# A change to a kernel

A Trainium2 kernel in raw Bass. Each change is traced through the code before it is run; then its result is given, and at the end why.

## The inputs

The reference program's inputs, by name, type and shape:

~~~text
x: float32 [1, 2048, 256]
ctx_768: float32 [1, 1601, 192]
g_xattn: float32 [1]
g_ffn: float32 [1]
L0_xattn_Wq: float32 [256, 256]
L0_xattn_bq: float32 [256]
L0_xattn_Wk: float32 [192, 256]
L0_xattn_bk: float32 [256]
L0_xattn_Wv: float32 [192, 256]
L0_xattn_bv: float32 [256]
L0_xattn_Wo: float32 [256, 256]
L0_xattn_bo: float32 [256]
L0_ffn_router_W: float32 [2, 256, 6]
L0_ffn_router_b: float32 [2, 6]
L0_ffn_gate_bias: float32 [2, 6]
L0_ffn_exp_Wup: float32 [6, 256, 256]
L0_ffn_exp_bup: float32 [6, 256]
L0_ffn_exp_Wg: float32 [6, 256, 256]
L0_ffn_exp_bg: float32 [6, 256]
L0_ffn_exp_Wdown: float32 [6, 256, 256]
L0_ffn_exp_bdown: float32 [6, 256]
L0_ffn_share_Wup: float32 [256, 512]
L0_ffn_share_bup: float32 [512]
L0_ffn_share_Wg: float32 [256, 256]
L0_ffn_share_bg: float32 [256]
L0_ffn_share_Wdown: float32 [256, 256]
L0_ffn_share_bdown: float32 [256]
L0_ffn_norm_w: float32 [2, 256]
~~~

## The kernel

This version passes the check below. Parts that the changes do not touch are left out, as marked.

~~~python
from contextlib import ExitStack
import numpy as np
import concourse.bass as bass
from concourse import mybir
F32 = mybir.dt.float32
F32R = mybir.dt.float32r
ALU = mybir.AluOpType
ACT = mybir.ActivationFunctionType
AX = mybir.AxisListType
P = 128
D = 256
C = D // P
NTOK = 2048
TILES = NTOK // P
GROUP = 512
NG = NTOK // GROUP
TG = GROUP // P
DC = 192
DR = DC - P
A, B, E, A_LO = 0, 1, 2, 3
Y, Y_LO, YB, YE = 0, 1, 2, 3
PASSES = ((A, Y), (A, Y_LO), (A_LO, Y), (B, YB), (E, YE))
ONE_HI, ONE_LO = 64, 96
KEYS = 1601
KPAD = KEYS + 1
KB = (KEYS + P - 1) // P
KROWS = [min(P, KEYS - b * P) for b in range(KB)]
SB = [(0, 512), (512, 1024), (1024, 1536), (1536, KPAD)]
TGRP = [range(0, 4), range(4, 8), range(8, 12), range(12, 13)]
NE = 6
ROUNDS = 2
UNITS = 2 + NE
GROUPS = ROUNDS * NG
SCALE = 1.0 / float(np.sqrt(D // 8))
LN_EPS = 1e-5
RMS_EPS = 1e-6
WQ, WK, WV, WO = 0, C * D, C * D + C * 3 * P, C * D + 2 * C * 3 * P
WA = WO + C * D
NW = 22
WCHUNK = NW * 2 * D // TILES
BQ, BU = 0, 2
BG = BU + 2 * UNITS
BDN = BG + 2 * UNITS
NWC = BDN + 2
NCOL = NWC + 2 * GROUPS
R_RB = 0
R_GB = R_RB + NE * GROUPS
R_G = R_GB + NE * GROUPS
NROW = R_G + 2
W_HI, W_LO, W_HI2 = 0, 32, 64
R_HI = 96
def up_index(k):
    return k if k < 2 else 4 + 3 * (k - 2)
def gate_index(k):
    return 2 if k < 2 else 5 + 3 * (k - 2)
def down_index(k):
    return 3 if k < 2 else 6 + 3 * (k - 2)
def wait(eng, sem, value):
    if isinstance(value, int) and value <= 0:
        return
    eng.wait_ge(sem, value)
def build(nc, x, ctxT, w_att, b_o, w_ffn, cols, rows, w_router, b_down, out):
    with ExitStack() as ctx:
        base = nc.sbuf_base
        place = [(base + 31) // 32 * 32]
        def at(name, shape, dt, offset):
            return nc.alloc_sbuf_tensor_at(name, shape, dt, offset=offset)
        def sb(name, shape, dt=F32):
            size = 4 * int(np.prod(shape[1:]))
            t = at(name, shape, dt, place[0])
            place[0] += (size + 31) // 32 * 32
            return t
        sems = {}
        def sem(name):
            sems[name] = ctx.enter_context(nc.semaphore(name))
            return sems[name]
# ... lines 77 to 101 left out
        yk = sb("yk", [P, 4, KPAD], F32R)
# ... lines 103 to 126 left out
        y_raw = sb("y_raw", [P, 2, KPAD])
# ... lines 128 to 130 left out
        wa_raw = sb("wa_raw", [P, WA])
# ... lines 132 to 169 left out
        ps = ctx.enter_context(nc.psum_tensor("ps", [P, 8, 512], F32))
        ld_cols, ld_rows, ld_small, ld_bo = sem("ld_cols"), sem("ld_rows"), sem("ld_small"), sem("ld_bo")
        ld_wqk, ld_wvo = sem("ld_wqk"), sem("ld_wvo")
# ... lines 173 to 175 left out
        zeroed, const, tg_done, ones_done = sem("zeroed"), sem("const"), sem("tg_done"), sem("ones_done")
        wa_split_hi, wa_split_lo = sem("wa_split_hi"), sem("wa_split_lo")
        y_split_hi, y_split_lo = sem("y_split_hi"), sem("y_split_lo")
        wqk_mm, wqk_act, wqk_dve = sem("wqk_mm"), sem("wqk_act"), sem("wqk_dve")
        zb_mm, zb_dve, bq_hi, bq_lo = sem("zb_mm"), sem("zb_dve"), sem("bq_hi"), sem("bq_lo")
        wvo_mm, wvo_act, wvo_dve, wvo_sum, wvo_e = (sem(n) for n in ("wvo_mm", "wvo_act", "wvo_dve", "wvo_sum", "wvo_e"))
        ye_one, y_ones = sem("ye_one"), sem("y_ones")
        ln_st, ln_ag, ln_var, ln_rs, ln_done = sem("ln_st"), sem("ln_ag"), sem("ln_var"), sem("ln_rs"), sem("ln_done")
        lnT_mm, lnT_act, lnT_dve = sem("lnT_mm"), sem("lnT_act"), sem("lnT_dve")
        z_mm, z_act = sem("z_mm"), sem("z_act")
        v_mm, v_act, v_dve = sem("v_mm"), sem("v_act"), sem("v_dve")
        w_done, wh_act, wh_done = sem("w_done"), sem("wh_act"), sem("wh_done")
        zs_32, zs_hi, zs_lo = sem("zs_32"), sem("zs_hi"), sem("zs_lo")
        s_mm, s_max, s_neg, s_max4, s_exp = sem("s_mm"), sem("s_max"), sem("s_neg"), sem("s_max4"), sem("s_exp")
        t_mm, t_act, t_dve = sem("t_mm"), sem("t_act"), sem("t_dve")
        o_mm, o_inv, o_sc, o_x2, o_keep, o_bn, o_ag, o_var, o_rs, o_n = (sem(n) for n in (
            "o_mm", "o_inv", "o_sc", "o_x2", "o_keep", "o_bn", "o_ag", "o_var", "o_rs", "o_n"))
        n_mm, n_act = sem("n_mm"), sem("n_act")
# ... lines 194 to 204 left out
        def f(ap):
            return ap.bitcast(F32)
        SCORE = [0, 1, 2, 3]
        TBANK = [4, 5]
        OBANK, XBANK = 6, 7
        HB, GB, DB, BB, RB = [0, 1], [2, 3], [4, 5], 6, 7
# ... lines 211 to 214 left out
        V_AFTER = {1: range(0, 7), 2: range(7, KB)}
# ... lines 216 to 223 left out
        def bank_of(*job):
            return jobs.index(job) % 8
        def bank_free(eng, *job):
            before = jobs.index(job) - 8
            if before >= 0:
                kind, *which = jobs[before]
                eng.wait_ge(*freed[kind](*which))
        block = ctx.enter_context(nc.Block())
        @block.sync
        def _(sp):
            xt = x.rearrange("(t p) d -> p t d", p=P)
            def load_x(g):
                sp.dma_start(x2[:, TG * g:TG * g + TG, :], xt[:, TG * g:TG * g + TG, :]).then_inc(ld_x[g], 16)
            load_x(0)
            sp.dma_start(wa_raw[:, 0:WV], w_att[:, 0:WV]).then_inc(ld_wqk, 16)
            sp.dma_start(colp[:], cols).then_inc(ld_cols, 16)
            sp.dma_start(wa_raw[:, WV:WA], w_att[:, WV:WA]).then_inc(ld_wvo, 16)
            sp.dma_start(bo_rows[:], b_o).then_inc(ld_bo, 16)
            load_x(1)
            for b, (lo, hi) in enumerate(SB):
                hi = min(hi, KEYS)
                sp.dma_start(y_raw[:, :, lo:hi], ctxT[:, :, lo:hi]).then_inc(ld_y[b], 16)
            load_x(2)
            load_x(3)
            sp.dma_start(rowp[:], rows.broadcast_to([P, NROW])).then_inc(ld_rows, 16)
            sp.dma_start(wr_raw[:], w_router).then_inc(ld_small, 16)
            sp.wait_ge(zeroed, 1)
            for p0 in (W_HI, W_LO, W_HI2):
                sp.dma_start(bd_raw[p0:p0 + NE, :], b_down).then_inc(ld_small, 16)
            sp.dma_start(stage[:], w_ffn[:, 0:WCHUNK]).then_inc(ld_w, 16)
            with sp.Fori(1, TILES) as m:
                sp.wait_ge(w_done, m)
                sp.dma_start(stage[:], w_ffn[:, bass.ds(m * WCHUNK, WCHUNK)]).then_inc(ld_w, 16)
            ot = out.rearrange("(t p) d -> p t d", p=P)
            for g in range(NG):
                sp.wait_ge(f_dve, TG * (g + 1))
                sp.dma_start(ot[:, TG * g:TG * g + TG, :], x2[:, TG * g:TG * g + TG, :]).then_inc(out_done, 16)
            sp.wait_ge(out_done, 16 * NG)
        @block.gpsimd
        def _(pool):
            nc.gpsimd.memset(bd_raw[:], 0.0).then_inc(zeroed, 1)
            nc.gpsimd.memset(y_raw[:, :, KEYS:KPAD], 0.0).then_inc(zeroed, 1)
            nc.gpsimd.memset(ident[:], 0.0).then_inc(zeroed, 1)
            nc.gpsimd.memset(tri[:], 0.0).then_inc(zeroed, 1)
            nc.gpsimd.memset(wp[:], 0.0).then_inc(zeroed, 1)
            nc.gpsimd.memset(half[:], -0.5).then_inc(const, 1)
            pool.wait_ge(zeroed, 5)
            nc.gpsimd.affine_select(out=ident[:], in_=ident[:], compare_op=ALU.not_equal, fill=1.0,
                                    base=0, pattern=[[-1, P]], channel_multiplier=1).then_inc(const, 1)
            nc.gpsimd.affine_select(out=tri[:], in_=tri[:], compare_op=ALU.is_ge, fill=1.0,
                                    base=0, pattern=[[-1, NE], [1, NE]], channel_multiplier=0).then_inc(const, 1)
            def ln_root(g):
                pool.wait_ge(ln_var, g + 1)
                t = slice(TG * g, TG * g + TG)
                nc.gpsimd.tensor_tensor(rstd[:, t], var[:, t], half[:].broadcast_to([P, TG]), ALU.pow).then_inc(ln_rs, 1)
            pool.wait_ge(const, 2)
            nc.gpsimd.tensor_tensor(ones_col[:], ident[:, ONE_HI:ONE_HI + 1], ident[:, ONE_LO:ONE_LO + 1], ALU.add).then_inc(ye_one, 1)
            ln_root(0)
            pool.wait_ge(ye_one, 1)
            pool.wait_ge(ln_rs, 1)
            nc.gpsimd.tensor_copy(yk[DR:P, YE, :], ones_col[DR:P, :].broadcast_to([DR, KPAD])).then_inc(y_ones, 1)
            pool.wait_ge(y_ones, 1)
            for g in range(1, NG):
                ln_root(g)
            def attention_rstd(t):
                pool.wait_ge(o_var, t + 1)
                nc.gpsimd.tensor_tensor(rstd[:, bass.ds(t, 1)], var[:, bass.ds(t, 1)], half[:], ALU.pow).then_inc(o_rs, 1)
            def split_z(t):
                nc.gpsimd.tensor_copy(z32[:, A:B + 1, :], state[:, :, bass.ds(t * P, P)]).then_inc(zs_32, 1)
                nc.gpsimd.tensor_copy(z32[:, E, :], z_e[:, bass.ds(t * P, P)]).then_inc(zs_32, 1)
                pool.wait_ge(zs_32, 2 * t + 2)
                pool.wait_ge(zs_hi, 2 * t + 2)
                nc.gpsimd.tensor_tensor(zt[:, A_LO, :], z32[:, A, :], f(zt[:, A, :]), ALU.subtract).then_inc(zs_lo, 1)
                pool.wait_ge(zs_lo, 3 * t + 1)
                nc.gpsimd.tensor_tensor(zt[DR:P, B, :], z32[DR:P, B, :], f(zt[DR:P, B, :]), ALU.subtract).then_inc(zs_lo, 1)
                pool.wait_ge(zs_lo, 3 * t + 2)
                row = slice(ONE_LO, ONE_LO + 1)
                nc.gpsimd.tensor_tensor(zt[row, E, :], z32[row, E, :], f(zt[row, E, :]), ALU.subtract).then_inc(zs_lo, 1)
                pool.wait_ge(zs_lo, 3 * t + 3)
            pool.wait_ge(z_act, 3)
            split_z(0)
            pool.wait_ge(ld_small, 64)
            wr = "p u c e -> p (u c e)"
            nc.gpsimd.tensor_copy(wr_hi[:].rearrange(wr), wr_raw[:]).then_inc(wh_done, 1)
            nc.gpsimd.tensor_copy(bd_hi[:], bd_raw[:]).then_inc(wh_done, 1)
            pool.wait_ge(wh_done, 2)
            nc.gpsimd.tensor_tensor(wr_lo[:].rearrange(wr), wr_raw[:], f(wr_hi[:]).rearrange(wr), ALU.subtract).then_inc(const, 1)
            nc.gpsimd.tensor_copy(bd[0:W_HI2, :], f(bd_hi[0:W_HI2, :])).then_inc(const, 1)
            pool.wait_ge(const, 5)
            nc.gpsimd.tensor_tensor(bd[W_HI2:P, :], bd_raw[W_HI2:P, :], f(bd_hi[W_HI2:P, :]), ALU.subtract).then_inc(const, 1)
# ... lines 314 to 322 left out
            def split_input(u):
                lo = (u % NG) * GROUP
                pool.wait_ge(xs_act, u + 1)
                nc.gpsimd.tensor_tensor(xs_lo[:], state[:, :, bass.ds(lo, GROUP)], f(xs_hi[:]),
                                        ALU.subtract).then_inc(xs_pool, 1)
            def norm(u):
                for c in range(C):
                    pool.wait_ge(sqh_act, C * u + c + 1)
                    nc.gpsimd.tensor_tensor(sq_lo[:], sq[:], f(sq_hi[:]), ALU.subtract).then_inc(sq_pool, 1)
                pool.wait_ge(ms_dve, u + 1)
                nc.gpsimd.tensor_tensor(root[:], msum[:], half[:].broadcast_to([P, TG]), ALU.pow).then_inc(ms_pool, 1)
# ... lines 334 to 341 left out
        def _(act):
# ... lines 343 to 348 left out
            def ln_high(g):
                for c in range(C):
                    act.wait_ge(lnT_mm, C * g + c + 1)
                    nc.scalar.copy(ln_hi[:, g % 2, c, :], ps[:, bank_of("T", g, c), :]).then_inc(lnT_act, 1)
            def z_out(g):
                for part in (A, B, E):
                    act.wait_ge(z_mm, 3 * g + part + 1)
                    columns = slice(GROUP * g, GROUP * g + GROUP)
                    nc.scalar.activation(z_e[:, columns] if part == E else state[:, part, columns], ps[:, bank_of("z", g, part), :],
                                         ACT.Identity, bias=zbias[:, part:part + 1]).then_inc(z_act, 1)
            def y_high(b):
                lo, hi = SB[b]
                act.wait_ge(ld_y[b], 16)
                nc.scalar.copy(yk[:, Y, lo:hi], y_raw[:, 0, lo:hi]).then_inc(y_split_hi, 1)
                nc.scalar.copy(yk[:, YB, lo:hi], y_raw[:, 1, lo:hi]).then_inc(y_split_hi, 1)
            def z_high(t):
                wait(act, s_mm, 4 * t)
                wait(act, zs_lo, 3 * t)
                nc.scalar.copy(zt[:, A:B + 1, :], state[:, :, bass.ds(t * P, P)]).then_inc(zs_hi, 1)
                nc.scalar.copy(zt[:, E, :], z_e[:, bass.ds(t * P, P)]).then_inc(zs_hi, 1)
# ... lines 369 to 395 left out
            def exponent(t):
                act.wait_ge(s_neg, t + 1)
                wait(act, t_mm, 4 * t)
                nc.scalar.activation(prob[:, 0:KEYS], ps[:, 0:4, :].rearrange("p b n -> p (b n)")[:, 0:KEYS], ACT.Exp,
                                     bias=negm[:, 0:1], scale=SCALE,
                                     accum_out=rsum[:, bass.ds(t, 1)]).then_inc(s_exp, 1)
            def high_halves(t):
                for i, grp in enumerate(TGRP):
                    act.wait_ge(t_mm, 4 * t + i + 1)
                    n, k0 = len(grp) * P, grp[0] * P
                    rows = KROWS[grp[0]]
                    nc.scalar.copy(pT_hi[0:rows, k0:k0 + n], ps[0:rows, TBANK[i % 2], 0:n]).then_inc(t_act, 1)
            def to_state(t):
                act.wait_ge(n_mm, t + 1)
                nc.scalar.copy(state[:, :, bass.ds(t * P, P)],
                               ps[:, XBANK, 0:D].rearrange("p (c n) -> p c n", c=C)).then_inc(n_act, 1)
            def weights_high(t):
                act.wait_ge(ld_w, 16 * (t + 1))
                nc.scalar.copy(w_hi[:, bass.ds(t * WCHUNK, WCHUNK)], stage[:]).then_inc(wh_act, 1)
            act.wait_ge(v_dve, KB)
            act.wait_ge(z_act, 3 * NG)
            act.wait_ge(const, 6)
            exponent(0)
            z_high(1)
            high_halves(0)
            weights_high(0)
            exponent(1)
            z_high(2)
            with act.Fori(1, TILES - 2) as t:
                high_halves(t)
                to_state(t - 1)
                weights_high(t)
                exponent(t + 1)
                z_high(t + 2)
            high_halves(TILES - 2)
            to_state(TILES - 3)
            weights_high(TILES - 2)
            exponent(TILES - 1)
            high_halves(TILES - 1)
            weights_high(TILES - 1)
            to_state(TILES - 2)
            to_state(TILES - 1)
            def input_high(u):
                wait(act, u_mm, 2 * UNITS * u)
                wait(act, d_mm, (UNITS - 1) * (u - 1))
                nc.scalar.copy(xs_hi[:], state[:, :, bass.ds((u % NG) * GROUP, GROUP)]).then_inc(xs_act, 1)
            def after_up(u, k):
                for c in range(C):
                    n = 2 * UNITS * u + 2 * k + c
                    act.wait_ge(u_mm, n + 1)
                    wait(act, a_mul, n + 1 - 4)
                    wait(act, g_mm, 2 * UNITS * u + 2 * (k - 2) + 2)
                    bias = colp[:, BU + 2 * k + c:BU + 2 * k + c + 1]
                    nc.scalar.activation(h32[:, k % 2, c, :], ps[:, HB[c], :], ACT.Identity, bias=bias).then_inc(u_act, 1)
                    nc.scalar.activation(h_hi[:, k % 2, c, :], ps[:, HB[c], :], ACT.Identity, bias=bias).then_inc(u_act, 1)
            def after_gate(u, k):
                for c in range(C):
                    n = 2 * UNITS * u + 2 * k + c
                    act.wait_ge(g_mm, n + 1)
                    wait(act, a_mul, n + 1 - 2)
                    nc.scalar.activation(sg[:, c, :], ps[:, GB[c], :], ACT.Silu,
                                         bias=colp[:, BG + 2 * k + c:BG + 2 * k + c + 1]).then_inc(g_act, 1)
            def square(u, c):
                act.wait_ge(y_dve, C * u + c + 1)
                if c:
                    act.wait_ge(ss_mm, C * u + c)
                nc.scalar.activation(sq[:], state[:, c, bass.ds((u % NG) * GROUP, GROUP)], ACT.Square).then_inc(sq_act, 1)
                act.wait_ge(sq_act, C * u + c + 1)
                nc.scalar.copy(sq_hi[:], sq[:]).then_inc(sqh_act, 1)
            def root_transposed(u):
                act.wait_ge(rT_mm, u + 1)
                nc.scalar.copy(rT[:], ps[:, RB, :]).then_inc(rT_act, 1)
            def group(u, first=False, last=False):
                for k in range(UNITS):
                    if k < UNITS - 1:
                        after_up(u, k + 1)
                    elif not last:
                        after_up(u + 1, 0)
                    after_gate(u, k)
                    if k == 0:
                        act.wait_ge(r_tanh, 2 * u + 1)
                        nc.scalar.activation(rt_w[:], rt_w[:], ACT.Tanh, scale=0.5).then_inc(r_tanh, 1)
                    if k == 1:
                        act.wait_ge(wT_mm, u + 1)
                        wait(act, d_mm, 7 * u)
                        nc.scalar.copy(wT[:], ps[:, RB, :]).then_inc(wT_act, 1)
                    if k in (1, 2) and not first:
                        square(u - 1, k - 1)
                    if k == 6 and not first:
                        root_transposed(u - 1)
                    if k == UNITS - 2 and not last:
                        input_high(u + 1)
            act.wait_ge(o_mm, TILES)
            act.wait_ge(n_mm, TILES)
            act.wait_ge(w_done, TILES)
            input_high(0)
            after_up(0, 0)
            group(0, first=True)
            with act.Fori(1, GROUPS - 1) as u:
                group(u)
            group(GROUPS - 1, last=True)
            for c in range(C):
                square(GROUPS - 1, c)
            root_transposed(GROUPS - 1)
        @block.vector
        def _(dve):
# ... lines 502 to 509 left out
            def weights_low_att(parts):
                for n, part in parts:
                    dve.wait_ge(wa_split_hi, n + 1)
                    nc.vector.tensor_tensor(wa_lo[:, part], wa_raw[:, part], f(wa_hi[:, part]), ALU.subtract).then_inc(wa_split_lo, 1)
            weights_low_att(((0, slice(WQ, WK)), (1, slice(WK, WV))))
            def stats(g):
                dve.wait_ge(ld_x[g], 16)
                for t in range(TG * g, TG * g + TG):
                    nc.vector.bn_stats(bn6[:, t, :], x2[:, t, :]).then_inc(ln_st, 1)
                dve.wait_ge(ln_st, TG * (g + 1))
                for t in range(TG * g, TG * g + TG):
                    nc.vector.bn_aggr(mv[:, t, :], bn6[:, t, :]).then_inc(ln_ag, 1)
                dve.wait_ge(ln_ag, TG * (g + 1))
                nc.vector.tensor_scalar(var[:, TG * g:TG * g + TG], mv[:, TG * g:TG * g + TG, 1], LN_EPS, None,
                                        ALU.add).then_inc(ln_var, 1)
            def normalize(g):
                dve.wait_ge(ln_rs, g + 1)
                wait(dve, lnT_mm, C * g)
                for i in range(TG):
                    t = TG * g + i
                    nc.vector.tensor_scalar(ln_xn[:, i, :], x2[:, t, :], mv[:, t, 0:1], rstd[:, t:t + 1],
                                            ALU.subtract, ALU.mult).then_inc(ln_done, 1)
            def ln_low(g):
                for c in range(C):
                    dve.wait_ge(lnT_act, C * g + c + 1)
                    nc.vector.tensor_tensor(ln_lo[:, g % 2, c, :], ps[:, bank_of("T", g, c), :], f(ln_hi[:, g % 2, c, :]),
                                            ALU.subtract).then_inc(lnT_dve, 1)
            dve.wait_ge(ld_cols, 16)
            bq = colp[:, BQ:BQ + C].unsqueeze(2)
            nc.vector.tensor_copy(bq2[:, :, 0:1], bq).then_inc(bq_hi, 1)
            dve.wait_ge(bq_hi, 1)
            nc.vector.tensor_tensor(bq2[:, :, 1:2], bq, f(bq2[:, :, 0:1]), ALU.subtract).then_inc(bq_lo, 1)
            stats(0)
            for m in range(C):
                dve.wait_ge(wqk_act, m + 1)
                nc.vector.tensor_tensor(wqk_lo[:, m, :], ps[:, bank_of("wqk", m), 0:3 * P], f(wqk_hi[:, m, :]),
                                        ALU.subtract).then_inc(wqk_dve, 1)
            normalize(0)
            dve.wait_ge(zb_mm, 1)
# ... lines 549 to 552 left out
            ln_low(0)
            def y_low(b):
                lo, hi = SB[b]
                dve.wait_ge(y_split_hi, 2 * b + 1)
                nc.vector.tensor_tensor(yk[:, Y_LO, lo:hi], y_raw[:, 0, lo:hi], f(yk[:, Y, lo:hi]),
                                        ALU.subtract).then_inc(y_split_lo, 1)
                dve.wait_ge(y_split_hi, 2 * b + 2)
                nc.vector.tensor_tensor(yk[0:DR, YE, lo:hi], y_raw[0:DR, 1, lo:hi], f(yk[0:DR, YB, lo:hi]),
                                        ALU.subtract).then_inc(y_split_lo, 1)
            normalize(1)
            y_low(0)
            dve.wait_ge(wvo_act, 1)
            nc.vector.tensor_tensor(wvo[:, A_LO, :], ps[:, bank_of("wvo", A), 0:D], f(wvo[:, A, :]), ALU.subtract).then_inc(wvo_dve, 1)
            dve.wait_ge(wvo_act, 2)
            nc.vector.tensor_tensor(wvo[DR:P, B, :], ps[DR:P, bank_of("wvo", B), 0:D], f(wvo[DR:P, B, :]),
                                    ALU.subtract).then_inc(wvo_dve, 1)
            dve.wait_ge(wvo_mm, 3)
            dve.wait_ge(ld_bo, 16)
            nc.vector.tensor_tensor(vo[:], ps[:, bank_of("wvo", E), 0:D], bo_rows[:], ALU.add).then_inc(wvo_sum, 1)
            dve.wait_ge(wvo_sum, 1)
            nc.vector.tensor_copy(wvo[:, E, :], vo[:]).then_inc(wvo_e, 1)
            dve.wait_ge(wvo_e, 1)
            row = slice(ONE_LO, ONE_LO + 1)
            nc.vector.tensor_tensor(wvo[row, E, :], vo[row, :], f(wvo[row, E, :]), ALU.subtract).then_inc(wvo_dve, 1)
            ln_low(1)
            for b in range(1, len(SB)):
                y_low(b)
            stats(2)
            normalize(2)
            stats(3)
            for g in range(1, NG):
                if g > 1:
                    for b in V_AFTER.get(g - 1, ()):
                        r = KROWS[b]
                        dve.wait_ge(v_act, b + 1)
                        nc.vector.tensor_tensor(v_lo[0:r, b, :], ps[0:r, bank_of("V", b), 0:D], f(v_hi[0:r, b, :]),
                                                ALU.subtract).then_inc(v_dve, 1)
                if g + 1 < NG:
                    ln_low(g + 1)
                if g + 2 < NG:
                    normalize(g + 2)
            def weights_low(t):
                part = bass.ds(t * WCHUNK, WCHUNK)
                dve.wait_ge(wh_act, t + 1)
                nc.vector.tensor_tensor(w_lo[:, part], stage[:], f(w_hi[:, part]), ALU.subtract).then_inc(w_done, 1)
            def bank_max(t, b):
                lo, hi = SB[b]
                dve.wait_ge(s_mm, 4 * t + b + 1)
                nc.vector.tensor_reduce(bmax[:, b:b + 1], ps[:, SCORE[b], 0:min(hi, KEYS) - lo], AX.X,
                                        ALU.max).then_inc(s_max, 1)
            def neg_max(t):
                dve.wait_ge(s_max, 4 * t + 4)
                nc.vector.tensor_reduce(bmax[:, 0:1], bmax[:, 0:4], AX.X, ALU.max).then_inc(s_max4, 1)
                dve.wait_ge(s_max4, t + 1)
                nc.vector.tensor_scalar(negm[:], bmax[:, 0:1], -SCALE, None, ALU.mult).then_inc(s_neg, 1)
            def low_half(t, i):
                grp = TGRP[i]
                n, k0, rows = len(grp) * P, grp[0] * P, KROWS[grp[0]]
                dve.wait_ge(t_act, 4 * t + i + 1)
                nc.vector.tensor_tensor(pT_lo[0:rows, k0:k0 + n], ps[0:rows, TBANK[i % 2], 0:n],
                                        f(pT_hi[0:rows, k0:k0 + n]), ALU.subtract).then_inc(t_dve, 1)
            def residual(t):
                one = bass.ds(t, 1)
                dve.wait_ge(s_exp, t + 1)
                nc.vector.reciprocal(rinv[:, one], rsum[:, one]).then_inc(o_inv, 1)
                dve.wait_ge(o_inv, t + 1)
                nc.vector.tensor_tensor(rinv[:, one], rinv[:, one], tanh_g[:, 0:1], ALU.mult).then_inc(o_sc, 1)
                dve.wait_ge(o_sc, t + 1)
                dve.wait_ge(o_mm, t + 1)
                row = x2[:, one, :].rearrange("p a n -> p (a n)")
                nc.vector.scalar_tensor_tensor(out=o_row[:], in0=ps[:, OBANK, 0:D], scalar=rinv[:, one], in1=row,
                                               op0=ALU.mult, op1=ALU.add).then_inc(o_x2, 1)
                dve.wait_ge(o_x2, t + 1)
                nc.vector.bn_stats(bn6[:, 0, :], o_row[:]).then_inc(o_bn, 1)
                dve.wait_ge(o_bn, t + 1)
                nc.vector.tensor_scalar(row, o_row[:], 1.0, None, ALU.mult).then_inc(o_keep, 1)
                nc.vector.bn_aggr(mv[:, 0, :], bn6[:, 0, :]).then_inc(o_ag, 1)
                dve.wait_ge(o_ag, t + 1)
                nc.vector.tensor_scalar(var[:, one], mv[:, 0, 1:2], LN_EPS, None, ALU.add).then_inc(o_var, 1)
            def normed(t):
                one = bass.ds(t, 1)
                dve.wait_ge(o_rs, t + 1)
                nc.vector.tensor_scalar(o_row[:], o_row[:], mv[:, 0, 0:1],
                                        rstd[:, one], ALU.subtract, ALU.mult).then_inc(o_n, 1)
            dve.wait_ge(tg_done, 2)
            for b in range(4):
                bank_max(0, b)
            neg_max(0)
            def attention_tile(t, first=False, last=False):
                low_half(t, 0)
                if not first:
                    residual(t - 1)
                low_half(t, 1)
                if not last:
                    bank_max(t + 1, 0)
                low_half(t, 2)
                if not first:
                    normed(t - 1)
                low_half(t, 3)
                if not last:
                    for b in range(1, 4):
                        bank_max(t + 1, b)
                    neg_max(t + 1)
                weights_low(t)
            attention_tile(0, first=True)
            with dve.Fori(1, TILES - 1) as t:
                attention_tile(t)
            attention_tile(TILES - 1, last=True)
            residual(TILES - 1)
            normed(TILES - 1)
            def h_low(u, k):
                for c in range(C):
                    n = 2 * UNITS * u + 2 * k + c
                    dve.wait_ge(u_act, 2 * n + 2)
                    nc.vector.tensor_tensor(h_lo[:, k % 2, c, :], h32[:, k % 2, c, :], f(h_hi[:, k % 2, c, :]),
                                            ALU.subtract).then_inc(u_dve, 1)
            def activated(u, k):
                for c in range(C):
# ... lines 671 to 689 left out
            CHAIN = 12
            def route_a(u):
                step = [0]
                def link(instruction):
                    step[0] += 1
                    instruction.then_inc(r_chain, 1)
                    dve.wait_ge(r_chain, CHAIN * u + step[0])
                def per_tile(row):
                    return rowp[:, bass.ds(row + u * NE, NE)].unsqueeze(1).broadcast_to([P, TG, NE])
# ... lines 699 to 716 left out
            def route_b(u):
                dve.wait_ge(r_tanh, 2 * u + 2)
                nc.vector.tensor_scalar(rt_w[:], rt_w[:], 0.5, 0.5, ALU.mult, ALU.add).then_inc(r_chain, 1)
                dve.wait_ge(r_chain, CHAIN * u + CHAIN - 1)
                nc.vector.tensor_tensor(rt_w[:], rt_w[:], rt_c[:], ALU.mult).then_inc(r_chain, 1)
                dve.wait_ge(r_chain, CHAIN * u + CHAIN)
                nc.vector.tensor_copy(rt_h[:], rt_w[:]).then_inc(r_dve, 1)
                dve.wait_ge(r_dve, 2 * u + 2)
                nc.vector.tensor_copy(wp[:, :, W_HI:W_HI + NE], f(rt_h[:])).then_inc(r_ready, 1)
                nc.vector.tensor_copy(wp[:, :, W_HI2:W_HI2 + NE], f(rt_h[:])).then_inc(r_ready, 1)
                nc.vector.tensor_tensor(wp[:, :, W_LO:W_LO + NE], rt_w[:], f(rt_h[:]), ALU.subtract).then_inc(r_ready, 1)
            def group_columns(u):
                return bass.ds((u % NG) * GROUP, GROUP)
            def y_out(u):
                dve.wait_ge(d_mm, (UNITS - 1) * (u + 1))
                for c in range(C):
                    s = state[:, c, group_columns(u)]
                    nc.vector.scalar_tensor_tensor(out=s, in0=ps[:, DB[c], :], scalar=bdn2[:, c:c + 1], in1=s,
                                                   op0=ALU.add, op1=ALU.add).then_inc(y_dve, 1)
            def mean_square(u):
                dve.wait_ge(ss_mm, C * u + C)
                nc.vector.tensor_reduce(msum[:], ps[:, RB, 0:2 * TG * C].rearrange("p (c i n) -> p n i c", c=C, n=2)[:, 0, :, :],
                                        AX.X, ALU.add).then_inc(ms_sum, 1)
                dve.wait_ge(ms_sum, u + 1)
                nc.vector.tensor_scalar(msum[:], msum[:], 1.0 / D, RMS_EPS, ALU.mult, ALU.add).then_inc(ms_dve, 1)
            def root_halves(u):
                dve.wait_ge(ms_pool, u + 1)
                nc.vector.tensor_copy(root_h[:], root[:]).then_inc(rh_dve, 1)
                dve.wait_ge(rh_dve, u + 1)
                nc.vector.tensor_copy(wp[:, :, R_HI:R_HI + 1], f(root_h[:]).unsqueeze(2)).then_inc(rr_dve, 1)
                nc.vector.tensor_tensor(wp[:, :, R_HI + 1:R_HI + 2], root[:].unsqueeze(2), f(root_h[:]).unsqueeze(2),
                                        ALU.subtract).then_inc(rr_dve, 1)
            def rms(u):
                dve.wait_ge(rb_mm, u + 1)
                for c in range(C):
                    s = state[:, c, group_columns(u)]
                    nc.vector.scalar_tensor_tensor(out=s, in0=s, scalar=colp[:, bass.ds(NWC + c + u * C, 1)],
                                                   in1=ps[:, RB, :], op0=ALU.mult, op1=ALU.mult).then_inc(y_norm, 1)
            def group(u, first=False, last=False):
                for k in range(UNITS):
                    if k == 0:
                        route_a(u)
                    if k == UNITS - 1 and not first:
                        rms(u - 1)
                    if k < UNITS - 1:
                        h_low(u, k + 1)
                    elif not last:
                        h_low(u + 1, 0)
                    if k == 4 and not first:
                        mean_square(u - 1)
                    if k == 5 and not first:
                        root_halves(u - 1)
                    activated(u, k)
                    if k == 0:
                        route_b(u)
                        if not first:
                            y_out(u - 1)
            dve.wait_ge(o_mm, TILES)
            dve.wait_ge(w_done, TILES)
            dve.wait_ge(n_mm, TILES)
            h_low(0, 0)
            group(0, first=True)
            with dve.Fori(1, GROUPS - 1) as u:
                group(u)
            group(GROUPS - 1, last=True)
            y_out(GROUPS - 1)
# ... lines 783 to 790 left out
        def _(pe):
            def product(dst, terms):
                last = None
                n = 3 * len(terms)
                i = 0
                for wh, wl, xh, xl in terms:
                    for w, v in ((wh, xh), (wh, xl), (wl, xh)):
                        last = nc.tensor.matmul(dst, w, v, start=(i == 0), stop=(i == n - 1))
                        i += 1
                return last
            def halves(start, n):
                return wa_hi[:, start:start + n], wa_lo[:, start:start + n]
# ... lines 803 to 814 left out
            def x_transposes(g):
                pe.wait_ge(ln_done, TG * (g + 1))
                for c in range(C):
                    bank_free(pe, "T", g, c)
                    for i in range(TG):
                        m = nc.tensor.transpose(ps[:, bank_of("T", g, c), i * P:i * P + P], ln_xn[:, i, c * P:c * P + P], ident[:])
                    m.then_inc(lnT_mm, 1)
            x_transposes(0)
            pe.wait_ge(wa_split_lo, 4)
            for part in (A, B, E):
                bank_free(pe, "wvo", part)
                product(ps[:, bank_of("wvo", part), 0:D],
                        [halves(WV + c * 3 * P + part * P, P) + halves(WO + c * D, D) for c in range(C)]).then_inc(wvo_mm, 1)
            x_transposes(1)
            pe.wait_ge(wqk_dve, C)
            for g in range(NG):
# ... lines 831 to 833 left out
                    columns = slice(part * P, part * P + P)
                    product(ps[:, bank_of("z", g, part), :],
                            [(wqk_hi[:, c, columns], wqk_lo[:, c, columns], ln_hi[:, g % 2, c, :], ln_lo[:, g % 2, c, :])
                             for c in range(C)]).then_inc(z_mm, 1)
                for b in V_AFTER.get(g, ()):
                    if b == 0:
                        pe.wait_ge(y_split_lo, 2 * len(SB))
                        pe.wait_ge(y_ones, 1)
                        pe.wait_ge(wvo_dve, 3)
                    r = KROWS[b]
                    bank_free(pe, "V", b)
                    for n, (left, right) in enumerate(PASSES):
                        m = nc.tensor.matmul(ps[0:r, bank_of("V", b), 0:D], yk[:, right, b * P:b * P + r], wvo[:, left, :],
                                             start=(n == 0), stop=(n == len(PASSES) - 1))
                    m.then_inc(v_mm, 1)
                if g + 2 < NG:
                    x_transposes(g + 2)
            def scores(t, b):
                lo, hi = SB[b]
                if b == 0:
                    pe.wait_ge(zs_lo, 3 * (t + 1))
                    wait(pe, s_exp, t)
                for n, (left, right) in enumerate(PASSES):
                    m = nc.tensor.matmul(ps[:, SCORE[b], 0:hi - lo], zt[:, left, :], yk[:, right, lo:hi],
                                         start=(n == 0), stop=(n == len(PASSES) - 1))
                m.then_inc(s_mm, 1)
            def transposes(t, i):
                if i == 0:
                    pe.wait_ge(s_exp, t + 1)
                wait(pe, t_dve, 4 * t + i - 1)
                for n, kb in enumerate(TGRP[i]):
                    r = KROWS[kb]
                    m = nc.tensor.transpose(ps[0:r, TBANK[i % 2], n * P:n * P + P], prob[:, kb * P:kb * P + r], ident[:])
                m.then_inc(t_mm, 1)
            def values(t):
                wait(pe, o_x2, t)
                for i, grp in enumerate(TGRP):
                    pe.wait_ge(t_dve, 4 * t + i + 1)
                    for kb in grp:
                        r = KROWS[kb]
                        ph, pl = pT_hi[0:r, kb * P:kb * P + P], pT_lo[0:r, kb * P:kb * P + P]
                        for n, (p, v) in enumerate(((ph, v_hi), (ph, v_lo), (pl, v_hi))):
                            m = nc.tensor.matmul(ps[:, OBANK, 0:D], p, v[0:r, kb, :], start=(kb == 0 and n == 0),
                                                 stop=(kb == KB - 1 and n == 2))
                m.then_inc(o_mm, 1)
            def normed_transposes(t):
                pe.wait_ge(o_n, t + 1)
                for c in range(C):
                    m = nc.tensor.transpose(ps[:, XBANK, c * P:c * P + P], o_row[:, c * P:c * P + P], ident[:])
                m.then_inc(n_mm, 1)
            def attention_tile(t, first=False, last=False):
                transposes(t, 0)
                transposes(t, 1)
                if not last:
                    scores(t + 1, 0)
                transposes(t, 2)
                if not last:
                    scores(t + 1, 1)
                transposes(t, 3)
                if not last:
                    scores(t + 1, 2)
                if not first:
                    normed_transposes(t - 1)
                if not last:
                    scores(t + 1, 3)
                values(t)
            pe.wait_ge(v_dve, KB)
            pe.wait_ge(z_act, 3 * NG)
            for b in range(4):
                scores(0, b)
            attention_tile(0, first=True)
            with pe.Fori(1, TILES - 1) as t:
                attention_tile(t)
            attention_tile(TILES - 1, last=True)
            pe.wait_ge(n_act, TILES - 1)
            normed_transposes(TILES - 1)
            def w(m, c, e):
                start = (m * C + c) * D + e * P
                return w_hi[:, start:start + P], w_lo[:, start:start + P]
            def up(u, k):
                if k == 0:
                    pe.wait_ge(xs_pool, u + 1)
                for e in range(C):
                    n = 2 * UNITS * u + 2 * k + e
                    wait(pe, u_act, 2 * (n - 1))
                    product(ps[:, HB[e], :], [w(up_index(k), c, e) + (xs_hi[:, c, :], xs_lo[:, c, :])
                                              for c in range(C)]).then_inc(u_mm, 1)
            def gate(u, k):
                pe.wait_ge(u_dve, 2 * UNITS * u + 2 * k + 2)
                for e in range(C):
                    n = 2 * UNITS * u + 2 * k + e
                    wait(pe, g_act, n - 1)
                    product(ps[:, GB[e], :], [w(gate_index(k), c, e) + (h_hi[:, k % 2, c, :], h_lo[:, k % 2, c, :])
                                              for c in range(C)]).then_inc(g_mm, 1)
            def down(u, k):
                pe.wait_ge(a_split_lo, 2 * (UNITS - 1) * u + 2 * k)
                if k == 1:
                    wait(pe, y_dve, C * u)
                for e in range(C):
                    i = 0
# ... lines 934 to 941 left out
            def down_biases(u):
                pe.wait_ge(wT_act, u + 1)
                for e in range(C):
                    nc.tensor.matmul(ps[:, DB[e], :], bd[:, e * P:e * P + P], wT[:], start=False, stop=False)
            def expert_weights(u, k):
                pe.wait_ge(wT_act, u + 1)
                wait(pe, a_fin, 2 * (UNITS - 1) * u + 2 * (k - 1))
                nc.tensor.matmul(ps[:, BB, :], pick[:, k - 2, :], wT[:], start=True, stop=True).then_inc(b_mm, 1)
            def router_weights(u):
                pe.wait_ge(r_ready, 3 * u + 3)
                for i in range(TG):
                    m = nc.tensor.transpose(ps[:, RB, i * P:i * P + P], wp[:, i, :], ident[:])
                m.then_inc(wT_mm, 1)
            def squares(u, c):
                pe.wait_ge(sq_pool, C * u + c + 1)
                for i in range(TG):
                    col = 2 * (c * TG + i)
                    nc.tensor.matmul(ps[:, RB, col:col + 2], sq_hi[:, i * P:i * P + P], ones2[:], start=True, stop=False)
                    m = nc.tensor.matmul(ps[:, RB, col:col + 2], sq_lo[:, i * P:i * P + P], ones2[:], start=False, stop=True)
                m.then_inc(ss_mm, 1)
            def root_transposes(u):
                pe.wait_ge(rr_dve, 2 * u + 2)
                for i in range(TG):
                    m = nc.tensor.transpose(ps[:, RB, i * P:i * P + P], wp[:, i, :], ident[:])
                m.then_inc(rT_mm, 1)
            def root_broadcast(u):
                pe.wait_ge(rT_act, u + 1)
                nc.tensor.matmul(ps[:, RB, :], pick[:, NE, :], rT[:], start=True, stop=True).then_inc(rb_mm, 1)
            def group(u, first=False, last=False):
                for k in range(UNITS):
                    if k < UNITS - 1:
                        up(u, k + 1)
                    elif not last:
                        up(u + 1, 0)
                        router_gates(u + 1)
                    gate(u, k)
                    if k >= 2:
                        expert_weights(u, k)
                        down(u, k - 1)
                    if k == 0 and not first:
                        down(u - 1, UNITS - 1)
                    if k == 1:
                        router_weights(u)
                    if k == 2:
                        down_biases(u)
                        if not first:
                            squares(u - 1, 0)
                    if k == 3 and not first:
                        squares(u - 1, 1)
                    if k == 5 and not first:
                        root_transposes(u - 1)
                    if k == 6 and not first:
                        root_broadcast(u - 1)
            def router_gates(u):
                wait(pe, y_norm, C * (u - 1))
                for i in range(TG):
                    n = 0
                    for c in range(C):
                        xh, xl = xs_hi[:, c, i * P:i * P + P], xs_lo[:, c, i * P:i * P + P]
                        rh = wr_hi[:, bass.ds(u, 1), c, :].rearrange("p a e -> p (a e)")
                        rl = wr_lo[:, bass.ds(u, 1), c, :].rearrange("p a e -> p (a e)")
                        for a, b in ((xh, rh), (xh, rl), (xl, rh)):
                            m = nc.tensor.matmul(ps[:, RB, i * P:i * P + NE], a, b, start=(n == 0), stop=(n == 5))
                            n += 1
                m.then_inc(r_mm, 1)
            pe.wait_ge(w_done, TILES)
            pe.wait_ge(n_act, TILES)
            up(0, 0)
            router_gates(0)
            pe.wait_ge(ones_done, 2 + NE)
            group(0, first=True)
            with pe.Fori(1, GROUPS - 1) as u:
                group(u)
            group(GROUPS - 1, last=True)
# ... lines 1016 to 1021 left out
            for t in range(TILES):
                g = t // TG
                pe.wait_ge(y_norm, C * (NG + g + 1))
                wait(pe, f_dve, t - 7)
                for c in range(C):
                    m = nc.tensor.transpose(ps[:, t % 8, c * P:c * P + P], state[:, c, t * P:t * P + P], ident[:])
                m.then_inc(f_mm, 1)
def kernel(**inputs):
# ... lines 1030 to 1032 left out
    def rows_by_partition(w, p):
        k = w.shape[0] // p
        return w.reshape(k, p, w.shape[1]).transpose(1, 0, 2).reshape(p, k * w.shape[1])
    def columns(v):
        return v.reshape(-1, C, P).transpose(2, 0, 1).reshape(P, -1)
    y = a["ctx_768"][0].T
    ctxT = np.stack([y[:P], np.concatenate([y[P:], y[P:]])], axis=1)
    def parts(w, bias):
        e = np.zeros((D, P), w.dtype)
        e[:, :DR], e[:, ONE_HI], e[:, ONE_LO] = w[:, P:], bias, bias
        return np.concatenate([w[:, :P], w[:, P:], w[:, P:], e], axis=1)
    w_att = np.concatenate([rows_by_partition(w, P) for w in (
        a["L0_xattn_Wq"].T, parts(a["L0_xattn_Wk"].T, a["L0_xattn_bk"]), parts(a["L0_xattn_Wv"].T, a["L0_xattn_bv"]),
        a["L0_xattn_Wo"])], axis=1)
# ... lines 1047 to 1064 left out
    args = [nc.dram_tensor(k, v.shape, mybir.dt.from_np(v.dtype), kind="ExternalInput").ap() for k, v in arrays.items()]
    o = nc.dram_tensor("out", (NTOK, D), F32, kind="ExternalOutput").ap()
# ... lines 1067 to 1070 left out
~~~

## The check

Each version is built for the chip and then run in the instruction-level simulator with its race detector on. The run must end, and the outputs must be finite and agree with the reference within bounds. A version can fail by a data race, a semaphore race, a deadlock, NaN or inf, wrong values, a read of memory that it has not written, or a refusal by the build. The simulator fills memory that was never written with NaN and refuses most reads of bytes that still belong to an earlier tile. The race detector takes semaphore waits and drains, with what follows from them, as order. Queue order serves between TensorE's matmuls and transposes, except in the row-tile case below; on another engine it does not order a compute instruction's write after an earlier compute instruction's read, whatever the distance. It also counts as data races, when nothing orders them, two engines on one PSUM bank and 32-partition quadrant, reads included; two matmuls from different row tiles of one tiling mode into one bank and quadrant; and two Pool instructions in which different Q7 cores both read or both write the same 16 partitions, the cores being counted from each operand's start partition. A wait on an engine's compute instruction covers its earlier compute instructions. Most reads of SBUF or PSUM bytes last written under another tensor's name are refused, padding included.

## Change 1, to the kernel above

~~~diff
--- before.py
+++ after.py
@@ -179,7 +179,7 @@
         wqk_mm, wqk_act, wqk_dve = sem("wqk_mm"), sem("wqk_act"), sem("wqk_dve")
         zb_mm, zb_dve, bq_hi, bq_lo = sem("zb_mm"), sem("zb_dve"), sem("bq_hi"), sem("bq_lo")
         wvo_mm, wvo_act, wvo_dve, wvo_sum, wvo_e = (sem(n) for n in ("wvo_mm", "wvo_act", "wvo_dve", "wvo_sum", "wvo_e"))
-        ye_one, y_ones = sem("ye_one"), sem("y_ones")
+        ye_low, ye_one, y_ones = sem("ye_low"), sem("ye_one"), sem("y_ones")
         ln_st, ln_ag, ln_var, ln_rs, ln_done = sem("ln_st"), sem("ln_ag"), sem("ln_var"), sem("ln_rs"), sem("ln_done")
         lnT_mm, lnT_act, lnT_dve = sem("lnT_mm"), sem("lnT_act"), sem("lnT_dve")
         z_mm, z_act = sem("z_mm"), sem("z_act")
@@ -234,8 +234,8 @@
             xt = x.rearrange("(t p) d -> p t d", p=P)
             def load_x(g):
                 sp.dma_start(x2[:, TG * g:TG * g + TG, :], xt[:, TG * g:TG * g + TG, :]).then_inc(ld_x[g], 16)
+            sp.dma_start(wa_raw[:, 0:WV], w_att[:, 0:WV]).then_inc(ld_wqk, 16)
             load_x(0)
-            sp.dma_start(wa_raw[:, 0:WV], w_att[:, 0:WV]).then_inc(ld_wqk, 16)
             sp.dma_start(colp[:], cols).then_inc(ld_cols, 16)
             sp.dma_start(wa_raw[:, WV:WA], w_att[:, WV:WA]).then_inc(ld_wvo, 16)
             sp.dma_start(bo_rows[:], b_o).then_inc(ld_bo, 16)
@@ -285,6 +285,14 @@
             pool.wait_ge(y_ones, 1)
             for g in range(1, NG):
                 ln_root(g)
+                if g == 1:
+                    pool.wait_ge(ln_rs, 2)
+                    for b, (lo, hi) in enumerate(SB):
+                        pool.wait_ge(y_split_hi, 2 * b + 2)
+                        wait(pool, ye_low, b)
+                        nc.gpsimd.tensor_tensor(yk[0:DR, YE, lo:hi], y_raw[0:DR, 1, lo:hi], f(yk[0:DR, YB, lo:hi]),
+                                                ALU.subtract).then_inc(ye_low, 1)
+                    pool.wait_ge(ye_low, len(SB))
             def attention_rstd(t):
                 pool.wait_ge(o_var, t + 1)
                 nc.gpsimd.tensor_tensor(rstd[:, bass.ds(t, 1)], var[:, bass.ds(t, 1)], half[:], ALU.pow).then_inc(o_rs, 1)
@@ -419,22 +427,21 @@
             z_high(1)
             high_halves(0)
             weights_high(0)
+            z_high(2)
             exponent(1)
-            z_high(2)
             with act.Fori(1, TILES - 2) as t:
                 high_halves(t)
+                weights_high(t)
+                z_high(t + 2)
+                exponent(t + 1)
                 to_state(t - 1)
-                weights_high(t)
-                exponent(t + 1)
-                z_high(t + 2)
             high_halves(TILES - 2)
-            to_state(TILES - 3)
             weights_high(TILES - 2)
             exponent(TILES - 1)
+            to_state(TILES - 3)
             high_halves(TILES - 1)
             weights_high(TILES - 1)
             to_state(TILES - 2)
-            to_state(TILES - 1)
             def input_high(u):
                 wait(act, u_mm, 2 * UNITS * u)
                 wait(act, d_mm, (UNITS - 1) * (u - 1))
@@ -467,6 +474,8 @@
                 nc.scalar.copy(rT[:], ps[:, RB, :]).then_inc(rT_act, 1)
             def group(u, first=False, last=False):
                 for k in range(UNITS):
+                    if k == UNITS - 2 and not last:
+                        input_high(u + 1)
                     if k < UNITS - 1:
                         after_up(u, k + 1)
                     elif not last:
@@ -483,12 +492,10 @@
                         square(u - 1, k - 1)
                     if k == 6 and not first:
                         root_transposed(u - 1)
-                    if k == UNITS - 2 and not last:
-                        input_high(u + 1)
             act.wait_ge(o_mm, TILES)
-            act.wait_ge(n_mm, TILES)
             act.wait_ge(w_done, TILES)
             input_high(0)
+            to_state(TILES - 1)
             after_up(0, 0)
             group(0, first=True)
             with act.Fori(1, GROUPS - 1) as u:
@@ -556,9 +563,6 @@
                 dve.wait_ge(y_split_hi, 2 * b + 1)
                 nc.vector.tensor_tensor(yk[:, Y_LO, lo:hi], y_raw[:, 0, lo:hi], f(yk[:, Y, lo:hi]),
                                         ALU.subtract).then_inc(y_split_lo, 1)
-                dve.wait_ge(y_split_hi, 2 * b + 2)
-                nc.vector.tensor_tensor(yk[0:DR, YE, lo:hi], y_raw[0:DR, 1, lo:hi], f(yk[0:DR, YB, lo:hi]),
-                                        ALU.subtract).then_inc(y_split_lo, 1)
             normalize(1)
             y_low(0)
             dve.wait_ge(wvo_act, 1)
@@ -575,10 +579,10 @@
             row = slice(ONE_LO, ONE_LO + 1)
             nc.vector.tensor_tensor(wvo[row, E, :], vo[row, :], f(wvo[row, E, :]), ALU.subtract).then_inc(wvo_dve, 1)
             ln_low(1)
+            stats(2)
+            normalize(2)
             for b in range(1, len(SB)):
                 y_low(b)
-            stats(2)
-            normalize(2)
             stats(3)
             for g in range(1, NG):
                 if g > 1:
@@ -640,19 +644,19 @@
             neg_max(0)
             def attention_tile(t, first=False, last=False):
                 low_half(t, 0)
-                if not first:
-                    residual(t - 1)
                 low_half(t, 1)
                 if not last:
                     bank_max(t + 1, 0)
                 low_half(t, 2)
                 if not first:
-                    normed(t - 1)
+                    residual(t - 1)
                 low_half(t, 3)
                 if not last:
                     for b in range(1, 4):
                         bank_max(t + 1, b)
                     neg_max(t + 1)
+                if not first:
+                    normed(t - 1)
                 weights_low(t)
             attention_tile(0, first=True)
             with dve.Fori(1, TILES - 1) as t:
@@ -773,7 +777,6 @@
                             y_out(u - 1)
             dve.wait_ge(o_mm, TILES)
             dve.wait_ge(w_done, TILES)
-            dve.wait_ge(n_mm, TILES)
             h_low(0, 0)
             group(0, first=True)
             with dve.Fori(1, GROUPS - 1) as u:
@@ -837,7 +840,8 @@
                              for c in range(C)]).then_inc(z_mm, 1)
                 for b in V_AFTER.get(g, ()):
                     if b == 0:
-                        pe.wait_ge(y_split_lo, 2 * len(SB))
+                        pe.wait_ge(y_split_lo, len(SB))
+                        pe.wait_ge(ye_low, len(SB))
                         pe.wait_ge(y_ones, 1)
                         pe.wait_ge(wvo_dve, 3)
                     r = KROWS[b]
@@ -892,11 +896,10 @@
                 transposes(t, 3)
                 if not last:
                     scores(t + 1, 2)
+                    scores(t + 1, 3)
+                values(t)
                 if not first:
                     normed_transposes(t - 1)
-                if not last:
-                    scores(t + 1, 3)
-                values(t)
             pe.wait_ge(v_dve, KB)
             pe.wait_ge(z_act, 3 * NG)
             for b in range(4):
@@ -905,8 +908,6 @@
             with pe.Fori(1, TILES - 1) as t:
                 attention_tile(t)
             attention_tile(TILES - 1, last=True)
-            pe.wait_ge(n_act, TILES - 1)
-            normed_transposes(TILES - 1)
             def w(m, c, e):
                 start = (m * C + c) * D + e * P
                 return w_hi[:, start:start + P], w_lo[:, start:start + P]
@@ -1005,8 +1006,10 @@
                             n += 1
                 m.then_inc(r_mm, 1)
             pe.wait_ge(w_done, TILES)
+            up(0, 0)
+            pe.wait_ge(n_act, TILES - 1)
+            normed_transposes(TILES - 1)
             pe.wait_ge(n_act, TILES)
-            up(0, 0)
             router_gates(0)
             pe.wait_ge(ones_done, 2 + NE)
             group(0, first=True)
~~~

### Trace

1. The hunks, in order.
- `ye_low` is a new semaphore.
- SP: the `wa_raw[:, 0:WV]` load moves before `load_x(0)`.
- Pool: after `ln_root(1)` come four subtractions into `yk[0:DR, YE, lo:hi]`, counted by `ye_low`.
- ACT attention: `z_high(t + 2)` and `weights_high(t)` move before `exponent(t + 1)`, and `to_state(t - 1)` moves to the end of the trip. The tail changes likewise.
- ACT groups: `input_high(u + 1)` moves to the start of k = 6, `n_mm >= TILES` goes, and `to_state(15)` follows `input_high(0)`.
- DVE setup: the YE half of `y_low` goes with its wait, and `stats(2)`, `normalize(2)` move before `y_low(1..3)`.
- DVE attention: `residual(t - 1)` goes after `low_half(t, 2)`, `normed(t - 1)` after `neg_max(t + 1)`, and the later `n_mm` wait goes.
- PE: V waits on `y_split_lo` 4 and `ye_low` 4. `normed_transposes(t - 1)` moves after `values(t)`. `up(0, 0)` precedes `normed_transposes(15)`.

2. SP. The two loads write different tensors and keep their own semaphores, `ld_wqk` and `ld_x[0]`. Nothing counts them together, so this closes.

3. Are the new Pool operands legal and written? `yk` and `y_raw` are SBUF, on partitions 0 to 63. `pool.wait_ge(y_split_hi, 2 * b + 2)` covers ACT's copy into `YB`, and that copy follows `act.wait_ge(ld_y[b], 16)`. Column 1601 of `y_raw` was zeroed under `pool.wait_ge(zeroed, 5)`. The ones go to partitions 64 to 127 of `YE`, a disjoint area, and are waited on. PE's `ye_low` 4 precedes the first V matmul. The count of `y_split_lo` is now one per bank, 4 in all, and matches.

4. Can Pool's wait for `y_split_hi` 8 block setup? DVE's `normalize(2)` needs `ln_rs` 3, so `ln_root(2)`, so all four `y_high`. In the passing code DVE reached `normalize(2)` only after `y_low(3)`, which waited on `y_split_hi` 8. ACT's `y_high(3)` therefore never depended on `normalize(2)`. ACT's placement of it is among the omitted lines, but that dependence settles the question. `ln_var` 3 comes from `stats(2)`, ahead of `normalize(2)`. No cycle shows.

5. ACT's loop, trip t = 1: `high_halves(1)`, `weights_high(1)`, `z_high(3)`, `exponent(2)`, `to_state(0)`. `z_high(3)` waits on `s_mm` 12 and `zs_lo` 9. Here `s_mm` 12 is `scores(2, 3)`, in PE's tile 1, which `exponent(2)` needed anyway through `s_neg` 3. PE's tile 1 reaches those scores after transposes fed by `high_halves(1)`, already issued. `weights_high(1)` needs `w_done` 1, from DVE's tile 0. The order of Pool's attention loop is left out, so its part in any cycle cannot be checked here.

6. Bank 7 (`XBANK`): is `to_state(t - 2)`'s read finished before `normed_transposes(t - 1)` writes? It used to be covered by `s_exp`, since `exponent(t)` followed `to_state(t - 2)`; that is now reversed. In the new order `values(t)` waits on `t_dve` 4t + 4. That low half waited on `t_act` 4t + 4, issued by `high_halves(t)`, which follows `to_state(t - 2)` on ACT. A middle trip, t = 7: `t_dve` 32 covers `to_state(5)`. For t = 15, `t_dve` 64 covers `high_halves(15)`, after `to_state(13)`. Bank 7 closes.

7. Bank 6 (`OBANK`): `values(t)` waits on `o_x2` t, raised by `residual(t - 1)` in DVE's tile t. That residual needs `o_mm` t, from PE's tile t - 1, and `low_half(t, 2)`, whose transposes precede `values(t)`. No cycle shows among these two queues.

8. `o_row`: what keeps `residual(t)` from overwriting it while `normed_transposes(t - 1)` still reads? The old code put those transposes before `values(t)`, so `dve.wait_ge(o_mm, t + 1)` covered them. Now they follow the matmul that raises `o_mm`. In a middle trip `residual(t)` sits after `low_half(t + 1, 2)`. For t = 7 that half waits on `t_act` 35, hence `t_mm` 35, raised by `transposes(8, 2)`, which PE issues after `normed_transposes(6)`. TensorE matmuls complete in program order by the Trainium skill's tensor engine page, and the check accepts that queue order. The loop trips close.

9. The last trip has no following tile. PE's `attention_tile(15, last=True)` ends with `values(15)`, raising `o_mm` to 16, and then `normed_transposes(14)`. The latter waits on `o_n` 15 and reads `o_row` in two transposes, raising `n_mm` to 15. DVE's tile 15 ends with `normed(14)` and `weights_low(15)`. Then `residual(15)` waits on `s_exp` 16, `o_inv` 16, `o_sc` 16 and `o_mm` 16, and writes `out=o_row[:]`.

10. Does any of those waits reach `n_mm` 15? `s_exp` 16 comes from `exponent(15)`, before `to_state(13)`. `weights_low(15)` waits on `wh_act` 16. ACT's preceding instructions are `high_halves(15)` and `to_state(13)`, which needs only `n_mm` 14. `to_state(14)`, the first consumer of `n_mm` 15, comes after `weights_high(15)`. `o_mm` 16 is met by the last matmul of `values(15)`, ahead of the transposes. In the other direction, `normed_transposes(14)` waits only on `o_n` 15. The DVE write and the PE reads of `o_row` are therefore unordered, on every schedule.

11. The feed-forward start. `up(0, 0)` waits on `xs_pool` 1. ACT's `input_high(0)` follows `to_state(14)`, whose `n_mm` 15 comes before `up(0, 0)` on PE. `to_state(15)` then needs `n_mm` 16, after `up(0, 0)`, which does not need it. `router_gates(0)` writes bank 7 after `n_act` 16. DVE's removed `n_mm` wait is replaced by `u_act`, since `after_up(0, 0)` follows `to_state(15)`. Moving `input_high(u + 1)` before `after_up(u, 7)` changes only ACT's order: its wait `u_mm` 16(u + 1) would name all sixteen products of group u, including unit 7's.

12. Does that last point block? At k = 6 of group 0, `input_high(1)` waits on `u_mm` 16, reached by `up(0, 7)`, which PE issues at its own k = 6. In that call e = 0 has n = 14 and waits on `u_act` 26. ACT has then done units 0 to 6, 28 increments. e = 1 waits on `u_act` 28, also reached. So `u_mm` reaches 16 without `after_up(0, 7)`. The other wait is `d_mm` -7, skipped for u = 1. It closes, and it comes later than step 9 in any case.

13. Weighing. The setup and loop reorderings close on printed waits, with Pool's loop unseen. What remains is `o_row` at the end of attention: `residual(15)` on DVE may write it while `normed_transposes(14)` on PE reads it, and no semaphore joins them. This race is certain for a detector that follows waits. The forecast is a data race on SBUF.

Verdict before the run: it fails with a data race (chance of passing: 4 in 100).

### Result

The version failed with a data race.

~~~text
RaceCondition: Single-core race (core 0)
WRITE(o_row_80) without proper synchronization with prior op READ(o_row_80) which is PE instruction #1392, but this WRITE is only synchronized with PE instructions through #1391.
Prior Instruction I-2928 :  PE Matmult wait:S[o_n]>=15 out=[dt.float32@ps_set+3584:[[4096, 128], [1, 128]]] in=[dt.float32@ident_51_set:[[128, 128], [1, 128]], dt.float32@o_row_80_set:[[256, 128], [1, 128]]] start_tensor_calc=True stop_tensor_calc=True is_transpose=True tile_size=(128, 128) tile_position=(0, 0) 
Current Instruction I-1438 : DVE TensorScalarPtr wait:S[o_mm]>=16 out=[dt.float32@o_row_80_set:[[256, 128], [1, 256]]] in=[dt.float32@ps_set+3072:[[4096, 128], [1, 256]], dt.float32@rinv_66_set+15:[[16, 128], [1, 1]], dt.float32@x2_63_set+3840:[[4096, 128], [1, 256]]] op0=AluOpType.mult reverse0=False op1=AluOpType.add reverse1=False apply_transpose=False is_tensor_scalar_addr=False is_scalar_tensor_tensor=True is_tensor_tensor_scan=False negate_second_output=False  update:S[o_x2]++1
~~~

## Trying a fix

Steps 9 and 10 found this. The WRITE is `residual(15)` (`o_mm` 16); the READ, PE #1392, is a transpose of `normed_transposes(14)` (`o_n` 15), just past the #1391 that the write covers. The tail alone lacks a later tile, so `n_mm` 15 must be waited on there.

~~~diff
--- before.py
+++ after.py
@@ -663,4 +663,5 @@
                 attention_tile(t)
             attention_tile(TILES - 1, last=True)
+            dve.wait_ge(n_mm, TILES - 1)
             residual(TILES - 1)
             normed(TILES - 1)
~~~

`n_mm` 15 is raised by the second transpose of `normed_transposes(14)`, so both reads end before `residual(15)` writes. Those transposes need `o_n` 15, raised earlier by DVE in tile 15, so no cycle arises. The sixteenth increment needs `o_n` 16 and is therefore ordered after the new wait. The feed-forward start has not yet been judged by the run; Pool's left-out order and the placements that may overlap are the remaining risk. Chance of passing: 82 in 100.

The patched version passed the check.

The run confirms that waiting for `n_mm` 15 removes the race; the patched version was not run on a chip. It cures the fault, keeping all of the change. It gives up the last tile's overlap of those transposes with `residual(15)`, whose two `rinv` instructions are held too, though they do not touch `o_row`. The overlapping placements in the patch's forecast were a guess at left-out lines. The setup hunks were not tested alone.

## Why change 1 failed

The rule is that a write over another engine's source must be ordered after that read, as by a wait on it or on something ordered after it. In the original kernel `normed_transposes(t - 1)` stood before `values(t)`, so `o_mm` covered it in every tile, the last included. The Trainium skill's overview calls unsynchronised concurrent access to one memory a real hazard, so a chip is exposed to a corrupted tile 14; whether the timing produces it is not run.

The trace in hindsight. The forecast was right, by the real cause. Step 8, which closed the loop trips, and steps 9 and 10 decided it. One number is false. Step 12 says "The other wait is `d_mm` -7, skipped for u = 1"; `(UNITS - 1) * (u - 1)` is 0 for u = 1, still skipped, and -7 belongs to u = 0. Step 1 is also wrong to say that `weights_high(t)` moves before `exponent(t + 1)`: it stood before it in the original loop too, and only `z_high(t + 2)` crosses `exponent(t + 1)` in that direction, while `to_state(t - 1)` moves to the end. Step 4 left ACT's placement of `y_high` unseen, and its "that dependence settles the question" goes too far: `y_low(1)` and `y_low(2)` now also come after `normalize(2)`, and the old order does not exclude that ACT's lines before `y_high(3)` wait on them. Step 5 left Pool's attention loop unseen. The patched version keeps both reorderings, so its pass settles that neither deadlocks under the check. It also settles, under the check, bank 7 and the moved `input_high`.

To carry over. When a reader is moved past the instruction whose semaphore let another engine overwrite its source, look for another wait that orders the overwrite after the read, and check the peeled last iteration separately: the later loop work that covers the other trips may be absent there, as it is here.
